# A change to a kernel

A Trainium2 kernel in raw Bass. Each change is traced through the code before it is run; then its result is given, and at the end why.

## The inputs

The reference program's inputs, by name, type and shape:

~~~text
x: float32 [3125, 256]
src: int32 [50000]
dst: int32 [50000]
edge_type_8: int32 [50000]
edge_weight: float32 [50000]
node_type_4: int32 [3125]
L0_gnn_W: float32 [256, 256]
L1_gnn_W1: float32 [256, 256]
L1_gnn_b1: float32 [256]
L1_gnn_W2: float32 [256, 256]
L1_gnn_b2: float32 [256]
L1_gnn_eps: float32 [1]
L1_gnn_offset: float32 [256]
L1_gnn_scale: float32 [256]
L2_gnn_Wq: float32 [256, 256]
L2_gnn_bq: float32 [256]
L2_gnn_Wk: float32 [256, 256]
L2_gnn_bk: float32 [256]
L2_gnn_Wv: float32 [256, 256]
L2_gnn_bv: float32 [256]
L3_gnn_k_linears: float32 [4, 256, 256]
L3_gnn_q_linears: float32 [4, 256, 256]
L3_gnn_v_linears: float32 [4, 256, 256]
L3_gnn_a_linears: float32 [4, 256, 256]
L3_gnn_relation_att: float32 [8, 4, 64, 64]
L3_gnn_relation_msg: float32 [8, 4, 64, 64]
L3_gnn_relation_pri: float32 [8, 4]
L3_gnn_skip: float32 [4]
~~~

## The kernel

This version passes the check below. Parts that the changes do not touch are left out, as marked.

~~~python
import concourse.bass as bass
from concourse import mybir
# ... lines 3 to 8 stand in the diff
AX = mybir.AxisListType
P = 128
D = 256
N_NODES, N_EDGES = 3125, 50000
NT = -(-N_NODES // P)
NP = NT * P
PAD_NODE = NP - 1
GT = 7
HALVES = 2
BODY = GT * HALVES
NB = -(-N_EDGES // (P * BODY))
TILES = NB * BODY
EP = TILES * P
CH = 4
ROWS = TILES // CH
NBR = 2 * TILES
BC = 7
BR = NBR // BC
MERGED = EP
ZERO_ROW = EP + NBR
PROWS = ZERO_ROW + 1
NL = 5
BIG = 1.0e30
RELS, TYPES = 8, 4
assert ROWS * CH == TILES and BR * BC == NBR and NT % NL == 0
class Chain:
    def __init__(self, eng, sem, base=0):
        self.eng, self.sem, self.base, self.n = eng, sem, base, 0
    def __call__(self, ins):
        self.n += 1
        ins.then_inc(self.sem, 1)
        self.eng.wait_ge(self.sem, self.base + self.n)
def wait(eng, sem, value):
    if isinstance(value, int) and value <= 0:
        return
    eng.wait_ge(sem, value)
def hold(eng, seen, sem, value):
    wait(eng, sem, value)
    eng.sem_inc(seen, 1)
# ... lines 48 to 52 left out
class Names:
    def __init__(self, nc, stack):
        self.nc, self.stack = nc, stack
    def sb(self, name, shape, dt=F32):
        return self.stack.enter_context(self.nc.sbuf_tensor(name, shape, dt))
    def ps(self, name, shape, dt=F32):
        return self.stack.enter_context(self.nc.psum_tensor(name, shape, dt))
    def sem(self, name):
        handle = self.nc.alloc_semaphore(name=name)
        self.stack.callback(self.nc.release_semaphore, handle)
        self.stack.callback(self.nc.gpsimd.sem_clear, handle)
        return handle
# ... lines 65 to 68 left out
def mid(ap, count):
    return ap.unsqueeze(1).to_broadcast([ap.shape[0], count, ap.shape[1]])
def constants(nc, k):
    with ExitStack() as st:
        a = Names(nc, st)
        s_fill = a.sem("c_fill")
        with nc.Block() as block:
            @block.gpsimd
            def _(pool):
                done = Chain(pool, s_fill)
                nc.gpsimd.iota(k.iota[:, :], [[1, P]], base=0, channel_multiplier=0,
                               allow_small_or_imprecise_dtypes=True)
                pool.memset(k.ident[:, :], 0.0)
# ... lines 82 to 84 left out
                pool.affine_select(out=k.ident[:, :], in_=k.ident[:, :], compare_op=ALU.not_equal, fill=1.0,
                                   base=0, pattern=[[-1, P]], channel_multiplier=1)
                pool.affine_select(out=k.tri[:, :], in_=k.tri[:, :], compare_op=ALU.is_gt, fill=0.0,
                                   base=0, pattern=[[-1, P]], channel_multiplier=1)
                done(pool.affine_select(out=k.tri_hi[:, :], in_=k.tri_hi[:, :], compare_op=ALU.is_gt, fill=0.0,
                                        base=0, pattern=[[1, NT]], channel_multiplier=-1))
                done(nc.gpsimd.tensor_copy(k.ident_bf[:, :], k.ident[:, :]))
def load_rows(sp, rows, source, sem, pad_tile_free):
    full = N_EDGES // P
    c, r = full // ROWS, full % ROWS
    sp.dma_start(rows[:, 0:c, :], source[0:c * ROWS * P].rearrange("(c t e) -> t c e", t=ROWS, e=P)).then_inc(sem, 16)
    sp.dma_start(rows[0:r, c, :], source[c * ROWS * P:full * P].rearrange("(t e) -> t e", e=P)).then_inc(sem, 16)
    sp.dma_start(rows[r:r + 1, c, 0:N_EDGES - full * P],
                 source[full * P:N_EDGES].rearrange("(t e) -> t e", t=1)).then_inc(sem, 16)
def edge_columns(nc, k, other, key, etype, weight):
    with ExitStack() as st:
# ... lines 101 to 105 left out
        turned = a.ps(k.tag + "ec_turned", [P, 4, CH, P])
        s_pad, s_load, s_row, s_turn, s_col, s_store = (a.sem(k.tag + "ec_" + n) for n in
                                                        ("pad", "load", "row", "turn", "col", "store"))
        with nc.Block() as block:
# ... lines 110 to 126 left out
            def _(dve):
                dve.wait_ge(s_load, 16 * 12)
                nc.vector.tensor_copy(rows_f[:, :, :, :], rows_i[:, :, :, :]).then_inc(s_row, 1)
                dve.wait_ge(s_turn, 1)
                done = Chain(dve, s_col)
                for n in range(4):
                    last = nc.vector.tensor_copy(k.rec[:, :, n].rearrange("p (c t) -> p c t", c=CH), turned[:, n, :, 0:ROWS])
# ... lines 134 to 143 left out
            def _(pe):
                pe.wait_ge(s_row, 1)
                for n in range(4):
                    for c in range(CH):
                        source = rows_w[:, c, :] if n == 3 else rows_f[:, n, c, :]
                        last = nc.tensor.transpose(turned[:, n, c, 0:ROWS], source, k.ident[0:ROWS, 0:ROWS])
                last.then_inc(s_turn, 1)
def degrees(nc, k):
    with ExitStack() as st:
# ... lines 153 to 156 left out
        s_hot, s_used, s_free, s_tot, s_pre, s_v, s_t, s_tt = (a.sem(k.tag + "dg_" + n) for n in
                                                 ("hot", "used", "free", "tot", "pre", "v", "t", "tt"))
        deg = a.sb(k.tag + "dg_deg", [NT, P])
        incl = a.sb(k.tag + "dg_incl", [NT, P])
        before = a.ps(k.tag + "dg_before", [NT, 1])
        ends = a.sb(k.tag + "dg_ends", [NT, 4, P])
        ei = a.sb(k.tag + "dg_ei", [NT, 8, P], I32)
        ef = a.sb(k.tag + "dg_ef", [NT, 8, P])
        turned = a.ps(k.tag + "dg_turned", [P, 2, 32])
        with nc.Block() as block:
            @block.vector
            def _(dve):
                def body(b):
                    for h in range(HALVES):
                        cols = bass.ds(b * BODY + h * GT, GT)
                        wait(dve, s_free, b * 2 + (h - 1))
                        nc.vector.tensor_tensor(hot_hi[:, h, :, :], mid(k.iota[:, 0:NT], GT), bcast(k.hi_col[:, cols], NT), ALU.is_equal)
                        nc.vector.tensor_tensor(hot_lo[:, h, :, :], mid(k.iota[:, :], GT), bcast(k.lo_col[:, cols], P), ALU.is_equal).then_inc(s_hot, 1)
                repeat(dve, NB, body)
                dve.wait_ge(s_used, 1)
                done = Chain(dve, s_v)
                done(nc.vector.tensor_copy(deg[:, :], hist[:, :]))
                done(nc.vector.memset(ef[:, 0, :], 0.0))
                done(nc.vector.tensor_tensor_scan(incl[:, :], ef[:, 0, :], deg[:, :], 0.0, ALU.add, ALU.add))
                dve.sem_inc(s_tot, 1)
                dve.wait_ge(s_pre, 1)
                e0, e1 = ends[:, 0, :], ends[:, 1, :]
                done(nc.vector.tensor_scalar(e1, incl[:, :], before[:, 0:1], None, ALU.add))
                done(nc.vector.tensor_tensor(e0, e1, deg[:, :], ALU.subtract))
                done(nc.vector.tensor_copy(k.first_pos[:, :], e0))
                done(nc.vector.tensor_scalar(ends[:, 2, :], e1, 1.0, 0.0, ALU.subtract, ALU.max))
# ... lines 188 to 192 left out
                done(nc.vector.tensor_scalar(ei[:, 5, :], ei[:, 1, :], P - 1, None, ALU.bitwise_and))
                done(nc.vector.tensor_copy(ef[:, 3:6, :], ei[:, 3:6, :]))
                t0, t1, tail = ef[:, 3, :], ef[:, 4, :], ef[:, 5, :]
                last, same, none, inside, across = (ef[:, n, :] for n in (6, 7, 0, 1, 2))
                done(nc.vector.tensor_scalar(last, tail, 0.0, None, ALU.is_equal))
                done(nc.vector.tensor_tensor(same, t0, t1, ALU.is_equal))
                done(nc.vector.tensor_scalar(inside, t0, float(P), float(P - 1), ALU.mult, ALU.add))
                done(nc.vector.tensor_tensor(inside, inside, e0, ALU.subtract))
                done(nc.vector.tensor_tensor(inside, inside, last, ALU.mult))
                done(nc.vector.tensor_tensor(inside, inside, e0, ALU.add))
                done(nc.vector.tensor_scalar(across, t1, 2.0, float(MERGED), ALU.mult, ALU.add))
                done(nc.vector.tensor_tensor(across, across, last, ALU.add))
                done(nc.vector.tensor_tensor(inside, inside, across, ALU.subtract))
                done(nc.vector.tensor_tensor(inside, inside, same, ALU.mult))
                done(nc.vector.tensor_tensor(inside, inside, across, ALU.add))
                done(nc.vector.tensor_scalar(none, deg[:, :], 0.0, None, ALU.is_equal))
                done(nc.vector.tensor_scalar(across, inside, -1.0, float(ZERO_ROW), ALU.mult, ALU.add))
                done(nc.vector.tensor_tensor(across, across, none, ALU.mult))
                done(nc.vector.tensor_tensor(inside, inside, across, ALU.add))
                dve.sem_inc(s_t, 1)
                dve.wait_ge(s_tt, 1)
                done(nc.vector.tensor_copy(k.sum_row[:, :], turned[:, 0, 0:NT]))
                done(nc.vector.tensor_copy(k.deg[:, :], turned[:, 1, 0:NT]))
            @block.tensor
            def _(pe):
                nc.tensor.matmul(hist[:, :], k.zeros_bf[:, 0:NT], k.zeros_bf[:, :], start=True, stop=False)
                def body(b):
                    for h in range(HALVES):
                        pe.wait_ge(s_hot, b * 2 + (h + 1))
                        for j in range(GT):
                            last = nc.tensor.matmul(hist[:, :], hot_hi[:, h, j, :], hot_lo[:, h, j, :],
                                                    start=False, stop=False)
                        last.then_inc(s_free, 1)
                repeat(pe, NB, body)
                nc.tensor.matmul(hist[:, :], k.zeros_bf[:, 0:NT], k.zeros_bf[:, :], start=False, stop=True).then_inc(s_used, 1)
                pe.wait_ge(s_tot, 1)
                nc.tensor.matmul(before[:, :], k.tri_hi[0:NT, 0:NT], incl[:, P - 1:P], start=True, stop=True).then_inc(s_pre, 1)
                pe.wait_ge(s_t, 1)
                nc.tensor.transpose(turned[:, 0, 0:NT], ef[:, 1, :], k.ident[0:NT, 0:NT])
                nc.tensor.transpose(turned[:, 1, 0:NT], deg[:, :], k.ident[0:NT, 0:NT]).then_inc(s_tt, 1)
def ranks(nc, k):
    with ExitStack() as st:
# ... lines 235 to 242 stand in the diff
        part = a.sb(k.tag + "rk_part", [P, 2, 2 * GT])
        index = a.sb(k.tag + "rk_index", [P, 2, GT], I32)
        rec_ring = a.sb(k.tag + "rk_rec_ring", [P, 2, GT, 4])
        table = a.ps(k.tag + "rk_table", [NT, GT + 1, P])
        picked = [a.ps(k.tag + f"rk_picked{h}", [P, 8, P]) for h in range(2)]
# ... lines 248 to 255 stand in the diff
                def body(b):
                    for h in range(HALVES):
                        wait(sp, s_free, b * 2 + (h - 1))
                        sp.dma_start(key_row[:, h, :], k.key_pad[bass.ds(b * (BODY * P) + h * GT * P, GT * P)]
                                     .partition_broadcast(P)).then_inc(s_row[h], 16)
# ... lines 261 to 275 stand in the diff
                        dve.sem_inc(s_hot, 1)
                        done(nc.vector.tensor_copy(key_ring[:, h, :], k.key_col[:, cols]))
                        dve.wait_ge(s_row[h], b * 16 + 16)
                        for j in range(GT):
                            done(nc.vector.scalar_tensor_tensor(
# ... lines 281 to 286 stand in the diff
                                out=junk[:, j, :], in0=picked[h][:, j, :], scalar=1.0, in1=hot_lo[:, h, j, :],
                                op0=ALU.mult, op1=ALU.mult, accum_out=part[:, h, GT + j:GT + j + 1]))
                        wait(dve, s_scat[h], b * (16 * GT))
                        done(nc.vector.tensor_copy(rec_ring[:, h, :, :], k.rec[:, cols, :]))
                        done(nc.vector.tensor_tensor(index[:, h, :], part[:, h, 0:GT], part[:, h, GT:2 * GT], ALU.add))
                        dve.sem_inc(s_index, 1)
                    assert done.n == PER
                repeat(dve, NB, body)
            @block.scalar
            def _(act):
# ... lines 297 to 303 stand in the diff
            @block.tensor
            def _(pe):
                def body(b):
                    for h in range(HALVES):
                        pe.wait_ge(s_hot, b * 2 + (h + 1))
                        for j in range(GT):
# ... lines 310 to 329 stand in the diff
            def _(pool):
                limit = pool.snap(pool.to_reg(EP - 1))
                def body(b):
                    for h in range(HALVES):
                        pool.wait_ge(s_index, b * 2 + (h + 1))
                        pool.sem_inc(s_seen, 1)
                        for j in range(GT):
                            pool.indirect_dma_start(k.rec_sorted, bass.IndirectOffsetOnAxis(ap=index[:, h, j:j + 1], axis=0),
                                                    rec_ring[:, h, j, :], None, bounds_check=limit, oob_is_err=False).then_inc(s_scat[h], 16)
                repeat(pool, NB, body)
                for h in range(HALVES):
                    pool.wait_ge(s_scat[h], 16 * GT * NB)
def edge_meta(nc, k):
    with ExitStack() as st:
        a = Names(nc, st)
        rows = a.sb(k.tag + "em_rows", [ROWS, CH, P, 4])
        start = a.sb(k.tag + "em_start", [ROWS, CH, P])
        pos = a.sb(k.tag + "em_pos", [ROWS, CH, P])
        slot = a.sb(k.tag + "em_slot", [ROWS, CH, P])
        last = a.sb(k.tag + "em_last", [ROWS, CH, P])
        reset = a.sb(k.tag + "em_reset", [ROWS, 2, CH, P])
        rel = a.sb(k.tag + "em_rel", [ROWS, CH, P])
        ends = a.sb(k.tag + "em_ends", [ROWS, CH, 2])
        zero = a.sb(k.tag + "em_zero", [ROWS, P])
        key = a.sb(k.tag + "em_key", [P, NBR])
        turned = [a.ps(k.tag + f"em_turned{n}", [P, CH, P]) for n in range(6)]
        s_load, s_v, s_rows, s_turn, s_store, s_key = (a.sem(k.tag + "em_" + n) for n in ("load", "v", "rows", "turn", "store", "key"))
        src, dst, typ, wgt = (rows[:, :, :, n] for n in range(4))
        with nc.Block() as block:
            @block.sync
            def _(sp):
# ... lines 361 to 363 left out
                for n in range(2 if k.attention else 0):
                    for heads in (8, 4):
                        for c in range(CH):
                            sp.dma_start(k.resets[n][heads][c * ROWS:(c + 1) * ROWS, :, :], mid(reset[:, n, c, :], heads)).then_inc(s_store, 16)
# ... lines 368 to 371 left out
            def _(dve):
                done = Chain(dve, s_v)
# ... lines 374 to 377 left out
                done(nc.vector.tensor_tensor(last[:, :, :], start[:, :, :], mid(k.iota[0:ROWS, :], CH), ALU.mult))
                for c in range(CH):
                    done(nc.vector.tensor_tensor_scan(pos[:, c, :], zero[:, :], last[:, c, :], 0.0, ALU.add, ALU.max))
                done(nc.vector.tensor_tensor(last[:, :, :], dst, dst[:, :, P - 1:P].to_broadcast([ROWS, CH, P]), ALU.is_equal))
                done(nc.vector.tensor_scalar(slot[:, :, :], pos[:, :, :], -1.0, float(P - 1), ALU.mult, ALU.add))
                done(nc.vector.tensor_tensor(slot[:, :, :], slot[:, :, :], last[:, :, :], ALU.mult))
                done(nc.vector.tensor_tensor(slot[:, :, :], slot[:, :, :], pos[:, :, :], ALU.add))
# ... lines 385 to 390 left out
                done(nc.vector.tensor_tensor(rel[:, :, :], rel[:, :, :], src, ALU.add))
                dve.sem_inc(s_rows, 1)
                dve.wait_ge(s_turn, 1)
                for out, n in ((k.slot, 0), (k.weight, 1), (k.other_idx, 2)) + (((k.start, 3), (k.key_idx, 4), (k.rel_idx, 5)) if k.attention else ()):
                    done(nc.vector.tensor_copy(out[:, :].rearrange("p (c t) -> p c t", c=CH), turned[n][:, :, 0:ROWS]))
# ... lines 396 to 398 left out
                if k.attention:
                    nc.vector.tensor_scalar(k.cut[:, 0, :], k.keep[0:8, :], 1.0, BIG, ALU.subtract, ALU.mult)
                    nc.vector.memset(k.cut[:, 1, NBR - 1:NBR], -BIG)
                    done(nc.vector.tensor_scalar(k.cut[:, 1, 0:NBR - 1], k.keep[0:8, 1:NBR], 1.0, BIG, ALU.subtract, ALU.mult))
            @block.tensor
            def _(pe):
                pe.wait_ge(s_rows, 1)
                for n, q in enumerate((slot[:, :, :], wgt, src, start[:, :, :], dst, rel[:, :, :])):
                    for c in range(CH):
                        ins = nc.tensor.transpose(turned[n][:, c, 0:ROWS], q[:, c, :], k.ident[0:ROWS, 0:ROWS])
                ins.then_inc(s_turn, 1)
class Shared:
    def __init__(self, a):
        self.iota, self.ident, self.tri, self.tri_hi = (
            a.sb(n, [P, w]) for n, w in (("iota", P), ("ident", P), ("tri", P), ("tri_hi", NT)))
# ... lines 414 to 418 left out
        self.iota, self.ident, self.tri, self.tri_hi = k.iota, k.ident, k.tri, k.tri_hi
# ... lines 420 to 440 left out
        o.first_pos = t.sb(tag + "first_pos", [NT, P])
# ... lines 442 to 446 left out
def sum_edges(nc, k, tag, table, partial, weighted):
    with ExitStack() as st:
        a = Names(nc, st)
        got = a.sb(tag + "got", [P, 2, GT, D])
        hot = a.sb(tag + "hot", [P, 2, GT, P])
# ... lines 452 to 455 left out
        s_out = [a.sem(f"{tag}s_out{h}") for h in range(2)]
        s_idx, s_seen, s_hot, s_v, s_acc, s_sums = (a.sem(tag + n) for n in ("s_idx", "s_seen", "s_hot", "s_v", "s_acc", "s_sums"))
        with nc.Block() as block:
# ... lines 459 to 461 left out
                def body(b):
                    for h in range(HALVES):
                        hold(pool, s_seen, s_acc, b * BODY + (h - 1) * GT)
                        nc.gpsimd.tensor_copy(idx[:, h, :], k.other_idx[:, bass.ds(b * BODY + h * GT, GT)]).then_inc(s_idx, 1)
                        hold(pool, s_seen, s_idx, b * 2 + (h + 1))
                        for j in range(GT):
                            pool.indirect_dma_start(got[:, h, j, :], None, table, bass.IndirectOffsetOnAxis(ap=idx[:, h, j:j + 1], axis=0),
                                                    bounds_check=limit, oob_is_err=False).then_inc(s_got[h], 16)
                repeat(pool, NB, body)
            @block.vector
            def _(dve):
                def body(b):
                    for h in range(HALVES):
                        cols = bass.ds(b * BODY + h * GT, GT)
                        wait(dve, s_acc, b * BODY + (h - 1) * GT)
                        ins = nc.vector.tensor_tensor(hot[:, h, :, :], mid(k.iota[:, :], GT), bcast(k.slot[:, cols], P), ALU.is_equal)
                        if weighted:
                            ins.then_inc(s_v, 1)
                            dve.wait_ge(s_v, b * 2 + (h + 1))
                            ins = nc.vector.tensor_tensor(hot[:, h, :, :], hot[:, h, :, :], bcast(k.weight[:, cols], P), ALU.mult)
                        ins.then_inc(s_hot, 1)
                repeat(dve, NB, body)
            @block.tensor
            def _(pe):
                def body(b):
                    for h in range(HALVES):
                        pe.wait_ge(s_hot, b * 2 + (h + 1))
                        pe.wait_ge(s_got[h], b * (16 * GT) + 16 * GT)
                        for j in range(GT):
                            wait(pe, s_sums, b * BODY + ((h - 1) * GT + j + 1))
                            nc.tensor.matmul(acc[j][:, 0:D], hot[:, h, j, :], got[:, h, j, :], start=True, stop=True).then_inc(s_acc, 1)
                repeat(pe, NB, body)
            @block.scalar
            def _(act):
                def body(b):
                    for h in range(HALVES):
                        wait(act, s_out[h], b * 16)
                        for j in range(GT):
                            act.wait_ge(s_acc, b * BODY + (h * GT + j + 1))
                            nc.scalar.copy(sums[:, h, j, :], acc[j][:, 0:D]).then_inc(s_sums, 1)
# ... lines 502 to 504 left out
                def body(b):
                    for h in range(HALVES):
                        sp.wait_ge(s_sums, b * BODY + (h + 1) * GT)
                        sp.dma_start(partial[bass.ds(b * (BODY * P) + h * GT * P, GT * P), :].rearrange("(t s) w -> s t w", s=P),
                                     sums[:, h, :, :]).then_inc(s_out[h], 16)
# ... lines 510 to 512 left out
def attend_edges(nc, k, tag, table, main_idx, limit_rows, own, heads, scale, partial):
# ... lines 514 to 516 left out
    with ExitStack() as st:
# ... lines 518 to 520 left out
        hot = a.sb(tag + "hot", [P, 2, GT, P])
# ... lines 522 to 532 left out
        s_out = [a.sem(f"{tag}s_out{h}") for h in range(2)]
        s_cut = [a.sem(f"{tag}s_cut{h}") for h in range(2)]
        s_idx, s_seen, s_v, s_read, s_score, s_flip, s_segmax, s_back, s_diff, s_exp, s_val, s_acc, s_sums = (
            a.sem(tag + "s_" + n) for n in ("idx", "seen", "v", "read", "score", "flip", "segmax", "back", "diff", "exp",
                                            "val", "acc", "sums"))
        with nc.Block() as block:
# ... lines 539 to 542 left out
                def body(b):
                    for h in range(HALVES):
                        cols = bass.ds(b * BODY + h * GT, GT)
                        hold(pool, s_seen, s_val, b * 2 + (h - 1))
                        nc.gpsimd.tensor_copy(idx[:, h, 0, :], main_idx[:, cols]).then_inc(s_idx, 1)
                        nc.gpsimd.tensor_copy(idx[:, h, 1, :], k.key_idx[:, cols]).then_inc(s_idx, 1)
                        hold(pool, s_seen, s_idx, b * 4 + (2 * h + 2))
                        for j in range(GT):
                            pool.indirect_dma_start(got[:, h, j, :], None, table, bass.IndirectOffsetOnAxis(ap=idx[:, h, 0, j:j + 1], axis=0),
                                                    bounds_check=limit, oob_is_err=False).then_inc(s_got[h], 16)
                            pool.indirect_dma_start(mine[:, h, j, :], None, own, bass.IndirectOffsetOnAxis(ap=idx[:, h, 1, j:j + 1], axis=0),
                                                    bounds_check=own_limit, oob_is_err=False).then_inc(s_got[h], 16)
                repeat(pool, NB, body)
            @block.sync
            def _(sp):
                def body(b):
                    for h in range(HALVES):
                        wait(sp, s_segmax, b * 2 + (h - 1))
                        for n in range(2):
                            sp.dma_start(cuts[:, h, n, :], k.resets[n][heads].rearrange("t h e -> (t h) e")[bass.ds(b * (BODY * heads) + h * GT * heads, HT), :]).then_inc(s_cut[h], 16)
                repeat(sp, NB, body)
            @block.vector
            def _(dve):
                PER = 2 * 8
                def body(b):
                    done = Chain(dve, s_v, b * PER)
                    for h in range(HALVES):
# ... lines 570 to 573 left out
                        dve.sem_inc(s_score, 1)
                        wait(dve, s_acc, b * BODY + (h - 1) * GT)
# ... lines 576 to 580 left out
                        dve.sem_inc(s_segmax, 1)
                        dve.wait_ge(s_back, b * 2 + (h + 1))
                        done(nc.vector.tensor_tensor(diff[:, h, :], score[:, h, :], flip[:, 2 + h, 0:HT], ALU.subtract))
                        dve.sem_inc(s_diff, 1)
# ... lines 585 to 590 left out
                        dve.sem_inc(s_val, 1)
# ... lines 592 to 594 left out
            def _(pe):
                def products(b, h):
                    pe.wait_ge(s_val, b * 2 + (h + 1))
                    for j in range(GT):
                        wait(pe, s_sums, b * BODY + ((h - 1) * GT + j + 1))
                        nc.tensor.matmul(acc[j][:, 0:W], hot[:, h, j, :], val[:, h, j, :], start=True, stop=True).then_inc(s_acc, 1)
                def body(b):
                    for h in range(HALVES):
                        hold(pe, s_read, s_score, b * 2 + (h + 1))
                        nc.tensor.transpose(flip[0:HT, h, :], score[:, h, :], k.ident[:, :]).then_inc(s_flip, 1)
                        hold(pe, s_read, s_segmax, b * 2 + (h + 1))
                        nc.tensor.transpose(flip[:, 2 + h, 0:HT], segmax[:, h, :], k.ident[0:HT, 0:HT]).then_inc(s_back, 1)
                        products(b, h)
                repeat(pe, NB, body)
            @block.scalar
            def _(act):
                def body(b):
                    for h in range(HALVES):
                        act.wait_ge(s_diff, b * 2 + (h + 1))
                        nc.scalar.activation(val[:, h, :, D:D + heads], diff[:, h, :].rearrange("p (t h) -> p t h", h=heads),
                                             ACT.Exp, scale=scale).then_inc(s_exp, 1)
                        wait(act, s_out[h], b * 16)
                        for j in range(GT):
                            act.wait_ge(s_acc, b * BODY + (h * GT + j + 1))
                            nc.scalar.copy(sums[:, h, j, :], acc[j][:, 0:W]).then_inc(s_sums, 1)
                        act.wait_ge(s_sums, b * BODY + (h + 1) * GT)
                        act.dma_start(partial[bass.ds(b * (BODY * P) + h * GT * P, GT * P), :].rearrange("(t s) w -> s t w", s=P),
                                      sums[:, h, :, :]).then_inc(s_out[h], 16)
# ... lines 623 to 625 left out
def merge(nc, k, tag, partial, heads, scale):
    W = D + 2 * heads
    with ExitStack() as st:
# ... lines 629 to 633 left out
        pick = a.sb(tag + "pick", [8, 2, P]) if heads else None
# ... lines 635 to 637 left out
        turn = [a.ps(f"{tag}turn{n}", [P, 2, 512]) for n in range(4 if heads else 2)]
        s_load, s_zero, s_turn, s_cols, s_v, s_f, s_scaled, s_total, s_back, s_rows, s_store, s_pick, s_exp, s_fac = (
            a.sem(tag + n) for n in ("load", "zero", "turn", "cols", "v", "f", "scaled", "total", "back", "rows", "store", "pick", "exp", "fac"))
        def parts(n):
            return ((0, 0, SPLIT[0] * BR), (1, SPLIT[0] * BR, NBR))
        with nc.Block() as block:
# ... lines 644 to 666 left out
            def _(pe):
# ... lines 668 to 672 left out
                ins.then_inc(s_turn, 1)
                if heads:
                    pe.wait_ge(s_pick, 3)
# ... lines 676 to 695 left out
            def _(dve):
                done = Chain(dve, s_v)
                dve.wait_ge(s_turn, 1)
# ... lines 699 to 701 left out
                if heads:
# ... lines 703 to 706 left out
                    dve.sem_inc(s_cols, 1)
# ... lines 708 to 712 left out
                    dve.sem_inc(s_f, 1)
# ... lines 714 to 722 left out
                dve.sem_inc(s_total, 1)
# ... lines 724 to 734 left out
                dve.sem_inc(s_rows, 1)
# ... lines 736 to 747 left out
def linear(nc, k, tag, source, chunks, weights, width, dest=None, relu=False, bias=None, types=1, stores=()):
    KC = chunks * types
    banks = -(-width // 512)
    with ExitStack() as st:
        a = Names(nc, st)
        turned = a.sb(tag + "turned", [P, 2, KC, P])
# ... lines 754 to 757 left out
        s_mask, s_flip, s_turned, s_acc, s_out, s_seen = (a.sem(tag + n) for n in ("mask", "flip", "turned", "acc", "out", "seen"))
        s_store = [a.sem(f"{tag}store{n}") for n in range(2)]
# ... lines 760 to 764 left out
        with nc.Block() as block:
            @block.tensor
            def _(pe):
                def body(b):
                    for j in range(NL):
# ... lines 770 to 774 left out
                        for q in range(KC):
                            last = nc.tensor.transpose(flip[n][:, q * P:(q + 1) * P],
                                                       masked[:, n, q // chunks, (q % chunks) * P:(q % chunks + 1) * P], k.ident[:, :])
                        last.then_inc(s_flip, 1)
                        pe.wait_ge(s_turned, b * NL + (j + 1))
                        wait(pe, s_out, b * NL + (j + 1 - before(j)))
                        for lo, hi in spans:
                            for q in range(KC):
                                last = nc.tensor.matmul(acc[n][:, lo:hi], turned[:, n, q, :], weights[:, q, lo:hi],
                                                        start=(q == 0), stop=(q == KC - 1 and bias is None))
                            if bias is not None:
                                last = nc.tensor.matmul(acc[n][:, lo:hi], k.ones[:, :], bias[:, lo:hi], start=False, stop=True)
                        last.then_inc(s_acc, 1)
                repeat(pe, NT // NL, body)
            @block.vector
            def _(dve):
                def body(b):
                    for j in range(NL):
                        c = b * NL + j
                        wait(dve, s_flip, b * NL + (j + 1 - before(j)))
                        if types > 1:
                            ins = nc.vector.tensor_tensor(masked[:, buf(j), :, :],
                                                          source[:, bass.ds(c, 1), :].to_broadcast([P, types, chunks * P]),
                                                          bcast(k.mask[:, bass.ds(c * types, types)], chunks * P), ALU.mult)
                        else:
                            ins = nc.vector.tensor_copy(masked[:, buf(j), :, :], source[:, bass.ds(c, 1), :])
                        ins.then_inc(s_mask, 1)
                repeat(dve, NT // NL, body)
            @block.scalar
            def _(act):
                def body(b):
                    for j in range(NL):
                        n = buf(j)
                        c = b * NL + j
                        act.wait_ge(s_flip, b * NL + (j + 1))
                        wait(act, s_acc, b * NL + (j + 1 - before(j)))
                        nc.scalar.copy(turned[:, n, :, :].rearrange("p q w -> p (q w)"), flip[n][:, 0:KC * P]).then_inc(s_turned, 1)
                        act.wait_ge(s_acc, b * NL + (j + 1))
                        if dest is None:
                            used = 3 if n == 0 else 2
                            wait(act, s_store[n], (b * used + j // 2) * (16 * len(stores)))
                            out = ring[:, n, :]
                        else:
                            out = dest[:, bass.ds(c, 1), 0:width].rearrange("p o w -> p (o w)")
                        nc.scalar.activation(out, acc[n][:, 0:width], ACT.Relu if relu else ACT.Copy).then_inc(s_out, 1)
                repeat(act, NT // NL, body)
            @block.sync
            def _(sp):
                def body(b):
                    for j in range(NL):
                        if stores:
                            sp.wait_ge(s_out, b * NL + (j + 1))
                        for table, col, lo, w in stores:
                            if dest is None:
                                data = ring[:, buf(j), lo:lo + w]
                            else:
                                data = dest[:, bass.ds(b * NL + j, 1), lo:lo + w].rearrange("p o w -> p (o w)")
                            sp.dma_start(table[bass.ds(b * (NL * P) + j * P, P), col:col + w], data).then_inc(s_store[buf(j)], 16)
# ... lines 833 to 836 left out
def normalise(nc, k, tag, y, tmp, eps, scale=None, offset=None, add=None):
    with ExitStack() as st:
        a = Names(nc, st)
        mean, var = a.sb(tag + "mean", [P, NT]), a.sb(tag + "var", [P, NT])
        s_v, s_var, s_std = (a.sem(tag + n) for n in ("v", "sv", "std"))
        with nc.Block() as block:
            @block.vector
            def _(dve):
# ... lines 845 to 851 left out
                dve.sem_inc(s_var, 1)
# ... lines 853 to 864 left out
def vector_steps(nc, k, tag, steps):
    with ExitStack() as st:
        a = Names(nc, st)
        s_v = a.sem(tag + "v")
# ... lines 869 to 874 left out
def zero_fill(nc, k, tag, *tensors):
    with ExitStack() as st:
        s_fill = Names(nc, st).sem(tag + "fill")
# ... lines 878 to 882 left out
def copies(nc, k, tag, moves):
    with ExitStack() as st:
        a = Names(nc, st)
        s_dma = a.sem(tag + "dma")
# ... lines 887 to 892 left out
def relate(nc, k, tag, kv, weights, table):
    with ExitStack() as st:
        a = Names(nc, st)
        rows = a.sb(tag + "rows", [P, 2, 2 * D])
        turned = a.sb(tag + "turned", [P, 2, 4 * P])
# ... lines 898 to 900 left out
        s_load = [a.sem(f"{tag}load{n}") for n in range(2)]
        s_store = [a.dma_sem(f"{tag}store{n}") for n in range(2)]
        s_flip, s_turned, s_seen, s_seen2 = (a.sem(tag + n) for n in ("s_flip", "s_turned", "seen", "seen2"))
        s_acc = [a.sem(f"{tag}acc_s{n}") for n in range(2)]
        s_out = [a.sem(f"{tag}out{n}") for n in range(2)]
        def before(j):
            return 1 if j == 0 else 2
        def copied(eng, copy, b, side):
            for j in range(NL):
                n = j % 2
                used = 3 if n == 0 else 2
                wait(eng, s_store[n], (b * used + j // 2) * 16)
                for q in (side, side + 2):
                    eng.wait_ge(s_acc[side], b * (2 * NL) + (2 * j + q // 2 + 1))
                    copy(ring[:, n, :, q * P:(q + 1) * P], acc[side][:, :].rearrange("p (r w) -> p r w", w=P)).then_inc(s_out[side], 1)
        with nc.Block() as block:
            @block.sync
            def _(sp):
                def body(b):
                    for j in range(NL):
                        wait(sp, s_flip, b * NL + (j + 1 - before(j)))
                        sp.dma_start(rows[:, j % 2, :], kv[bass.ds(b * (NL * P) + j * P, P), :]).then_inc(s_load[j % 2], 16)
# ... lines 923 to 925 left out
                def body(b):
                    for j in range(NL):
                        for side in range(2):
                            hold(pool, s_seen, s_out[side], b * (2 * NL) + 2 * (j + 1))
                        pool.dma_start(table.rearrange("(r n) w -> n r w", r=RELS)[bass.ds(b * (NL * P) + j * P, P), :, :],
                                       ring[:, j % 2, :, :]).then_inc(s_store[j % 2], 16)
# ... lines 932 to 935 left out
            def _(pe):
                def body(b):
                    for j in range(NL):
                        n = j % 2
                        used = 3 if n == 0 else 2
                        wait(pe, s_turned, b * NL + (j + 1 - before(j)))
                        hold(pe, s_seen2, s_load[n], (b * used + j // 2) * 16 + 16)
                        for q in range(4):
                            last = nc.tensor.transpose(flip[n][:, q * P:(q + 1) * P], rows[:, n, q * P:(q + 1) * P], k.ident[:, :])
                        last.then_inc(s_flip, 1)
                        pe.wait_ge(s_turned, b * NL + (j + 1))
                        for q in range(4):
                            wait(pe, s_out[q % 2], b * (2 * NL) + (2 * j + q // 2))
                            for lo in range(0, RELS * P, 512):
                                last = nc.tensor.matmul(acc[q % 2][:, lo:lo + 512], turned[:, n, q * P:(q + 1) * P],
                                                        weights[:, q, lo:lo + 512], start=True, stop=True)
                            last.then_inc(s_acc[q % 2], 1)
                repeat(pe, NT // NL, body)
            @block.scalar
            def _(act):
                def body(b):
                    for j in range(NL):
                        act.wait_ge(s_flip, b * NL + (j + 1))
                        wait(act, s_acc[1], b * (2 * NL) + 2 * (j + 1 - before(j)))
                        nc.scalar.copy(turned[:, j % 2, :], flip[j % 2][:, :]).then_inc(s_turned, 1)
                        n = j % 2
                        wait(act, s_store[n], (b * (3 if n == 0 else 2) + j // 2) * 16)
                        for q in (0, 2):
                            act.wait_ge(s_acc[0], b * (2 * NL) + (2 * j + q // 2 + 1))
                            nc.scalar.copy(ring[:, n, :, q * P:(q + 1) * P], acc[0][:, :].rearrange("p (r w) -> p r w", w=P)).then_inc(s_out[0], 1)
# ... lines 966 to 969 left out
def relation_weights(nc, k, a, ins, out):
    dk = D // 4
    with ExitStack() as st:
# ... lines 973 to 976 left out
        s_zero, s_load, s_flip, s_v = (t.sem("rw_" + n) for n in ("zero", "load", "flip", "v"))
        with nc.Block() as block:
# ... lines 979 to 983 left out
            def _(sp):
                sp.wait_ge(s_zero, 2)
                for kc in range(2):
                    for h2 in range(2):
                        lo, hi = h2 * dk, (h2 + 1) * dk
                        sp.dma_start(att[lo:hi, kc, :, lo:hi], ins["relation_att"][:, 2 * kc + h2].rearrange("r d e -> d r e")).then_inc(s_load, 16)
# ... lines 990 to 996 left out
            def _(pe):
                pe.wait_ge(s_load, 16 * 12)
                for kc in range(2):
                    for r in range(RELS):
                        last = nc.tensor.transpose(flip[:, kc * RELS + r, :], att[:, kc, r, :], k.ident[:, :])
                last.then_inc(s_flip, 1)
# ... lines 1003 to 1010 left out
def node_constants(nc, k, ins):
    with ExitStack() as st:
# ... lines 1013 to 1020 left out
        s_pad, s_load, s_v, s_row, s_kind, s_deg, s_root, s_exp = (a.sem("nc_" + n) for n in ("pad", "load", "v", "row", "skind", "deg", "sroot", "exp"))
        full = N_NODES // P
        with nc.Block() as block:
# ... lines 1024 to 1034 left out
            def _(pe):
                pe.wait_ge(s_row, 1)
                nc.tensor.transpose(kind[:, 0:NT], rows_f[:, :], k.ident[0:NT, 0:NT]).then_inc(s_kind, 1)
# ... lines 1038 to 1044 left out
            def _(dve):
# ... lines 1046 to 1049 left out
                dve.sem_inc(s_row, 1)
                done(nc.vector.tensor_scalar(some[:, :], k.deg[:, :], 1.0, None, ALU.max))
                dve.sem_inc(s_deg, 1)
# ... lines 1053 to 1075 left out
def program(nc, ins, out):
    WMAX = D + 16
    full = N_NODES // P
    with ExitStack() as st:
# ... lines 1080 to 1086 left out
        X, H, S = (b[:, :, 0:D] for b in bufs)
        def table(name, rows, width):
# ... lines 1089 to 1131 left out
        X, H, S = (b[:, :, 0:D] for b in bufs)
# ... lines 1133 to 1202 left out
~~~

## The check

Each version is built for the chip and then run in the instruction-level simulator with its race detector on. The run must end, and the outputs must be finite and agree with the reference within bounds. A version can fail by a data race, a semaphore race, a deadlock, NaN or inf, wrong values, a read of memory that it has not written, or a refusal by the build. The simulator fills memory that was never written with NaN and refuses most reads of bytes that still belong to an earlier tile.

## Change 1, to the kernel above

~~~diff
--- before.py
+++ after.py
@@ -3,6 +3,7 @@
 from contextlib import ExitStack
 F32 = mybir.dt.float32
 BF16 = mybir.dt.bfloat16
+F16 = mybir.dt.float16
 I32 = mybir.dt.int32
 ALU = mybir.AluOpType
 ACT = mybir.ActivationFunctionType
@@ -235,8 +236,11 @@
         a = Names(nc, st)
         hot_hi = a.sb(k.tag + "rk_hot_hi", [P, 2, GT, NT], BF16)
         hot_lo = a.sb(k.tag + "rk_hot_lo", [P, 2, GT, P], BF16)
-        hot_hi_t = a.sb(k.tag + "rk_hot_hi_t", [NT, 2, GT, P])
-        snap = a.sb(k.tag + "rk_snap", [NT, 2, GT + 1, P])
+        hot_hi_t = a.sb(k.tag + "rk_hot_hi_t", [NT, 2, GT, P], F16)
+        snap = a.sb(k.tag + "rk_snap", [NT, 2, GT, P], F16)
+        base = a.sb(k.tag + "rk_base", [NT, P])
+        base_i = a.sb(k.tag + "rk_base_i", [NT, 2, P], I32)
+        parts = a.sb(k.tag + "rk_parts", [NT, 2, 2, P], F16)
         key_row = a.sb(k.tag + "rk_key_row", [P, 2, GT * P])
         key_ring = a.sb(k.tag + "rk_key_ring", [P, 2, GT])
         junk = a.sb(k.tag + "rk_junk", [P, GT, P])
@@ -248,8 +252,8 @@
         turned = [a.ps(k.tag + f"rk_turned{h}", [NT, 8, P], BF16) for h in range(2)]
         s_row = [a.sem(k.tag + f"rk_row{h}") for h in range(2)]
         s_scat = [a.dma_sem(k.tag + f"rk_scat{h}") for h in range(2)]
-        s_hot, s_turn, s_turned, s_snap, s_table, s_pick, s_index, s_v, s_seen, s_free, s_taken = (
-            a.sem(k.tag + "rk_" + n) for n in ("hot", "turn", "turned", "snap", "stable", "pick", "index", "v", "seen", "free", "taken"))
+        s_hot, s_turn, s_turned, s_snap, s_table, s_pick, s_index, s_v, s_seen, s_free, s_taken, s_base = (
+            a.sem(k.tag + "rk_" + n) for n in ("hot", "turn", "turned", "snap", "stable", "pick", "index", "v", "seen", "free", "taken", "sbase"))
         with nc.Block() as block:
             @block.sync
             def _(sp):
@@ -261,15 +265,24 @@
                 repeat(sp, NB, body)
             @block.vector
             def _(dve):
-                PER = 2 * (4 + 2 * GT)
+                PER = 2 * (9 + 2 * GT)
                 def one_hots(h, tile):
                     cols = bass.ds(tile, GT)
                     nc.vector.tensor_tensor(hot_hi[:, h, :, :], mid(k.iota[:, 0:NT], GT), bcast(k.hi_col[:, cols], NT), ALU.is_equal)
                     return nc.vector.tensor_tensor(hot_lo[:, h, :, :], mid(k.iota[:, :], GT), bcast(k.lo_col[:, cols], P), ALU.is_equal)
-                Chain(dve, s_v)(one_hots(0, 0))
+                def split_base(done, h):
+                    done(nc.vector.tensor_copy(base_i[:, 0, :], base[:, :]))
+                    done(nc.vector.tensor_scalar(base_i[:, 1, :], base_i[:, 0, :], 255, None, ALU.bitwise_and))
+                    done(nc.vector.tensor_copy(parts[:, h, 0, :], base_i[:, 1, :]))
+                    done(nc.vector.tensor_tensor(parts[:, h, 1, :], base[:, :], base_i[:, 1, :], ALU.subtract))
+                    dve.sem_inc(s_base, 1)
+                start = Chain(dve, s_v)
+                start(one_hots(0, 0))
                 dve.sem_inc(s_hot, 1)
-                def body(b):
-                    done = Chain(dve, s_v, b * PER + 1)
+                start(nc.vector.tensor_copy(base[:, :], k.first_pos[:, :]))
+                split_base(start, 0)
+                def body(b):
+                    done = Chain(dve, s_v, b * PER + start.n)
                     for h in range(HALVES):
                         cols = bass.ds(b * BODY + h * GT, GT)
                         done(one_hots((h + 1) % 2, b * BODY + (h + 1) * GT))
@@ -281,6 +294,9 @@
                                 out=junk[:, j, :], in0=key_row[:, h, j * P:(j + 1) * P], scalar=key_ring[:, h, j:j + 1],
                                 in1=k.tri[:, :], op0=ALU.is_equal, op1=ALU.mult, accum_out=part[:, h, j:j + 1]))
                         dve.sem_inc(s_free, 1)
+                        dve.wait_ge(s_table, b * 2 + (h + 1))
+                        done(nc.vector.tensor_tensor(base[:, :], base[:, :], table[:, GT - 1, :], ALU.add))
+                        split_base(done, (h + 1) % 2)
                         dve.wait_ge(s_pick, b * 2 + (h + 1))
                         for j in range(GT):
                             done(nc.vector.scalar_tensor_tensor(
@@ -297,7 +313,7 @@
                 def body(b):
                     for h in range(HALVES):
                         act.wait_ge(s_table, b * 2 + (h + 1))
-                        nc.scalar.copy(snap[:, h, :, :], table[:, :, :]).then_inc(s_snap, 1)
+                        nc.scalar.copy(snap[:, h, :, :], table[:, 0:GT, :]).then_inc(s_snap, 1)
                         act.wait_ge(s_turn, b * 2 + (h + 1))
                         nc.scalar.copy(hot_hi_t[:, h, :, :], turned[h][:, 0:GT, :]).then_inc(s_turned, 1)
                 repeat(act, NB, body)
@@ -310,20 +326,20 @@
                             last = nc.tensor.transpose(turned[h][:, j, :], hot_hi[:, h, j, :], k.ident_bf[:, :])
                         last.then_inc(s_turn, 1)
                         hold(pe, s_taken, s_snap, b * 2 + h)
-                        first = isinstance(b, int) and h == 0
-                        base = k.first_pos[:, :] if first else snap[:, (h + 1) % 2, GT, :]
-                        for lo, hi in ((0, 4), (4, GT + 1)):
-                            nc.tensor.matmul(table[:, lo:hi, :], k.ident[0:NT, 0:NT], mid(base, hi - lo), start=True, stop=True)
-                            for j in range(min(hi - 1, GT)):
-                                lo_j = max(lo, j + 1)
+                        hold(pe, s_taken, s_base, b * 2 + (h + 1))
+                        for lo, hi in ((0, 4), (4, GT)):
+                            for j in range(hi):
+                                lo_j = max(lo, j)
                                 last = nc.tensor.matmul(table[:, lo_j:hi, :], hot_hi[:, h, j, :], mid(hot_lo[:, h, j, :], hi - lo_j),
-                                                        start=False, stop=True, skip_group_check=True)
+                                                        start=(j == 0), stop=True, skip_group_check=(j > 0))
                         last.then_inc(s_table, 1)
-                        pe.wait_ge(s_turned, b * 2 + (h + 1))
-                        pe.wait_ge(s_snap, b * 2 + (h + 1))
-                        wait(pe, s_index, b * 2 + (h - 1))
+                        hold(pe, s_taken, s_turned, b * 2 + (h + 1))
+                        hold(pe, s_taken, s_snap, b * 2 + (h + 1))
+                        hold(pe, s_taken, s_index, b * 2 + (h - 1))
                         for j in range(GT):
-                            last = nc.tensor.matmul(picked[h][:, j, :], hot_hi_t[:, h, j, :], snap[:, h, j, :], start=True, stop=True)
+                            terms = [parts[:, h, 0, :], parts[:, h, 1, :]] + ([snap[:, h, j - 1, :]] if j else [])
+                            for n, term in enumerate(terms):
+                                last = nc.tensor.matmul(picked[h][:, j, :], hot_hi_t[:, h, j, :], term, start=(n == 0), stop=(n == len(terms) - 1))
                         last.then_inc(s_pick, 1)
                 repeat(pe, NB, body)
             @block.gpsimd
~~~

### Trace

1. The diff, hunk by hunk.
   - The name `F16` is added.
   - `hot_hi_t` and `snap` become F16, and `snap` shrinks from GT+1 to GT slots. New SBUF buffers are `base` [25,128] F32, `base_i` [25,2,128] I32 and `parts` [25,2,2,128] F16.
   - A semaphore `s_base` is added.
   - Vector: `PER` becomes 2*(9+2*GT); `split_base` is added; a prologue copies `first_pos` to `base`.
   - Vector, per half: a wait on `s_table`, an add of `table[:, GT - 1, :]` to `base`, and a split into the other slot.
   - Scalar: `snap` copies `table[:, 0:GT, :]`.
   - Tensor: the base matmuls leave the table, a hold on `s_base` is added, three waits become holds, and `picked` becomes a sum of two or three matmuls.

2. Chain counts. Per half: one_hots 1, key_ring 1, first loop 7, base add 1, split 4, second loop 7, rec_ring and index 2. That is 23, and 9+14 = 23, so PER = 46 and `assert done.n == PER` holds. The prologue makes 1+1+4 = 6 increments, so `start.n` = 6. Body b=0 starts from 6, b=1 from 52, b=27 from 1248. Each agrees with the running total of `s_v`.

3. Do the table contents still give ranks? For (0,4), j=0 writes slots 0:4 with start, then j=1 adds to 1:4, j=2 to 2:4, j=3 to 3:4. Slots 0:4 are 4*128*4 = 2048 bytes, exactly one bank. For (4,7), j=0 to 4 write 4:7, j=5 writes 5:7, j=6 writes 6:7. Only j=0 has start, so the bank's bits are cleared once and later matmuls add. Slot j then holds the inclusive count of tiles 0..j. Tile j uses `snap[:, h, j - 1, :]`, the exclusive count, and tile 0 uses none. Slot 6 is the whole half's count, which is what `base` must gain. Slot 7 is never written and no longer read.

4. Are the F16 values exact? Counts reach at most 7*128 = 896, below 2048. `base_i & 255` gives 0..255. The high part is a multiple of 256 up to 50176 = 196*256, needing few significant bits and below F16's maximum of 65504. The one-hot is 0 or 1. Products accumulate in fp32 PSUM, so the base position is reassembled exactly.

5. Operand legality. Both matmul operands of `picked` are F16 with 25 partitions in and 128 out. The add has one PSUM input, `table`, and one SBUF input, both from partition 0. The subtract mixes F32 and I32 inputs; the Trainium skill states that VectorE computes in fp32 and converts integers exactly below 2^24, which covers 50176. The `bitwise_and` has I32 in and out, the form of the degree code. Scalar writes F16 to SBUF, not PSUM. Net SBUF falls: 7168+8192 bytes become 3584+3584+512+1024+1024.

6. The `picked` accumulation. For a fixed j, n=0 has start, n=1 and n=2 add. The next j starts again in the same bank and clears bits, but the earlier j's group is already finished and data stays. No two groups are interleaved, so no partial sum is overwritten.

7. `parts` across halves; let i = 2b+h. The prologue writes slot 0 and makes `s_base` 1. PE at i=0 holds for 1. Vector at i writes slot (i+1)%2 and makes `s_base` i+2; PE at i+1 holds for i+2. At i=20 vector makes 22 and PE at 21 wants 22; at i=55 the final value is 57 and PE's last wait was 56. Write after read: at i the slot was last read by the picks of i-1, and vector passed `dve.wait_ge(s_pick, ...)` with value i in its trip i-1. Every split operation goes through `done`, so `s_base` rises only after the writes complete.

8. Can PE overwrite `table` before vector reads slot 6? PE at i+1 holds for `s_base` i+2, which follows the add of trip i. It also holds `s_snap` at i+1 for the Scalar copy. Both readers are finished.

9. `snap`, `hot_hi_t` and `picked`. Scalar at i writes snap slot h after `s_table` i+1, and that matmul follows the picks of i-2 on PE, whose matmuls complete in program order by the Trainium skill's TensorE page. `hot_hi_t` follows `s_turn` likewise. `picked[h]` is guarded by `s_index` at i-1, set after vector's last read in trip i-2.

10. Deadlock? Vector i waits on table(i), which needs `s_base` from vector i-1 and snap(i-1). Pick(i) needs turned(i), snap(i) and index i-2. No edge points forward. Prologue order on Vector is `s_hot`, then the split, then the body, and PE at 0 needs exactly those.

11. Semaphore ordering. `s_table` can reach i+2 only after `s_base` i+2 and `s_snap` i+1, that is after both waiters passed i+1. `s_base` reaches i+2 only after vector saw `s_table` i+1, which follows PE's hold. `s_taken` is only incremented and no line of `ranks` waits on it. The wait forms that became holds keep their values.

12. Do Scalar and Vector meet in one bank? Both are released by `s_table` at i+1: Scalar reads slots 0:7, Vector reads slot 6, in bank two of `table`, quadrant 0. Nothing orders the two reads. The Trainium skill's PSUM page counts reads against reads by two engines in one bank and quadrant as a collision on the chip. No write is among them, so in the simulator the bytes cannot differ by order. In a middle trip, Scalar's copy starts as soon as table(i) ends, whereas Vector still has its second loop of i-1, index, one-hots and seven comparisons to do. At i=0 the distance is smaller. The access stays a real hazard whose finding depends on whether the detector counts two reads as a conflict, which the printed lines do not show.

13. Weighing. Counts, values, slots and semaphores close on printed lines. The riskiest new access is Vector's read of `table[:, GT - 1, :]`: against PE's next write it closes by `hold(pe, s_taken, s_base, b * 2 + (h + 1))`; against Scalar's read it is unordered but read-only. The forecast is a pass, with a PSUM bank conflict as the only serious alternative.

Verdict before the run: it passes the check (chance of passing: 57 in 100).

### Result

The version failed with a data race.

~~~text
PsumBankConflict: PSUM bank conflict (core 0): DVE READ(into_rk_table) and the earlier Activation READ(into_rk_table) both use PSUM bank 1, partitions 0-31, and nothing orders them: the earlier instruction is Activation instruction #1 and engine DVE is only synchronized with Activation instructions through #0.
Prior Instruction I-766 : ACT TensorCopy wait:S[into_rk_stable]>=1 out=[dt.float16@into_rk_snap_set:[[1792, 25], [1, 896]]] in=[dt.float32@into_rk_table_set:[[1024, 25], [1, 896]]]  update:S[into_rk_snap]++1
Current Instruction I-423 : DVE TensorTensor wait:S[into_rk_stable]>=1 out=[dt.float32@into_rk_base_set:[[128, 25], [1, 128]]] in=[dt.float32@into_rk_base_set:[[128, 25], [1, 128]], dt.float32@into_rk_table_set+768:[[1024, 25], [1, 128]]] op=AluOpType.add  update:S[into_rk_v]++1
~~~

## Trying a fix

Step 12 found it. The DVE TensorTensor reads slot 6 at element 768, byte 3072, in bank 1; ACT instruction #1 copies 896 elements across banks 0 and 1. Both carry only `into_rk_stable>=1`. The added `dve.wait_ge(s_table, ...)` must instead wait for the copy, which `s_snap` already signals.

~~~diff
--- before.py
+++ after.py
@@ -295,5 +295,5 @@
                                 in1=k.tri[:, :], op0=ALU.is_equal, op1=ALU.mult, accum_out=part[:, h, j:j + 1]))
                         dve.sem_inc(s_free, 1)
-                        dve.wait_ge(s_table, b * 2 + (h + 1))
+                        dve.wait_ge(s_snap, b * 2 + (h + 1))
                         done(nc.vector.tensor_tensor(base[:, :], base[:, :], table[:, GT - 1, :], ALU.add))
                         split_base(done, (h + 1) % 2)
~~~

`s_snap` reaches i+1 only when Scalar's copy has ended, and that copy waited for `s_table` i+1, so both the matmuls and the other reader precede the add. Its next increment follows `s_base` i+2, hence this wait. No cycle, count or space changes. Later trips and the F16 sum in `picked` may not have run before the stop, so a hidden fault there remains the main risk. Chance of passing: 85 in 100.

The patched version passed the check.

The pass confirms that with Vector waiting for the copy, the two reads of the bank are ordered, and that no later trip or the F16 sum in `picked` hid a fault the check finds; the patched version was not run on a chip. It cures the fault with the one edge needed, giving up only an overlap of copy and add. Reading `snap[:, h, GT - 1, :]` after the same wait would do too.

## Why change 1 failed

The rule is the Trainium skill's, in its PSUM page: two engines on one bank and 32-partition quadrant collide even when both only read, with error 1004 and mostly wrong data. A chip would be harmed whenever the two reads overlap in time (not run). Before the change Scalar alone read `table`; the running base left it through slot `GT` of `snap` in SBUF, and the tensor engine's next write held for `s_snap`.

The trace in hindsight. Step 12 found the exact pair, bank and quadrant, and cited the page that calls two reads a collision. It then argued that "in the simulator the bytes cannot differ by order" and left it open whether the detector counts two reads. Step 13 forecast a pass on that. The check as printed lists "a data race" and does not name bank conflicts, but a bank rule concerns access, not bytes, and the run counted the two unordered reads as a data race.

Step 12's remark that Vector is still busy when Scalar starts is timing, not order. No Vector wait on `s_snap`, or on a signal that follows this copy, came between the two reads; that shows the missing edge before any run.

Step 8 is sound for PE's next write but compares each reader only with PE. The patched version leaves the hold on `s_base` that it rests on in place. The counts in step 2 also hold, and the wait that was swapped changes none of them.

To carry over. When a second engine is given an access to a PSUM bank and 32-partition quadrant that another engine also uses, look for an order between the two accesses, by a direct wait or through a third engine. Two reads count as a conflict too, whatever bytes they touch.
